# LayerNorm centering for the later layers done from the fp32 residual, with tidied bookkeeping for the degree sums and constants

A Trainium2 kernel in raw Bass, reviewed for correctness before it was run.

## The reference

~~~python
import numpy as np
import jax
import jax.numpy as jnp
def _softmax(x, axis=-1):
    return jax.nn.softmax(x, axis=axis)
def _gelu(x):
    return jax.nn.gelu(x, approximate=True)
def _silu(x):
    return jax.nn.silu(x)
def _sigmoid(x):
    return jax.nn.sigmoid(x)
def _layernorm(x, axis=-1, eps=1e-05):
    m = jnp.mean(x, axis=axis, keepdims=True)
    v = jnp.var(x, axis=axis, keepdims=True)
    return (x - m) / jnp.sqrt(v + eps)
def _scatter_add(tgt, idx, src, axis=0):
    return tgt.at[idx].add(src)
def _segment_sum(src, seg, n):
    return jax.ops.segment_sum(src, seg, n)
kernel_name = 'mk_adj_preln_d4_adj_r2_a666d0'
def setup_inputs(seed: int=0):
    np.random.seed(seed)
    _w = jnp.asarray
    def _rec_inputs():
        import jax
        import jax.numpy as jnp
        _gk = jax.random.key(seed)
        x = -0.0005207 + 1.001 * jax.random.normal(jax.random.fold_in(_gk, 1), (4096, 128), jnp.float32)
        _a = jax.random.bernoulli(jax.random.fold_in(_gk, 2), 0.00195312, (4096, 4096))
        _a = jnp.logical_or(_a, jnp.swapaxes(_a, -1, -2))
        _a = jnp.logical_or(_a, jnp.eye(4096, dtype=bool))
        _af = _a.astype(jnp.float32)
        _af = _af * jax.random.uniform(jax.random.fold_in(_gk, 3), (4096, 4096), jnp.float32, 0.05, 1)
        adj = _af
        return (x, adj)
    x, adj = _rec_inputs()
    def _L0_gnn_setup():
        import jax, jax.numpy as jnp
        import numpy as np
        N = 8192
        F_IN = 128
        F_OUT = 128
        key = jax.random.key(seed)
        k1, k2, k3, k4 = jax.random.split(key, 4)
        features = jax.random.normal(k1, (N, F_IN), dtype=jnp.float32)
        adj = jax.random.uniform(k2, (N, N), dtype=jnp.float32)
        kernel = jax.random.normal(k3, (F_IN, F_OUT), dtype=jnp.float32) * 0.02
        bias = jax.random.normal(k4, (F_OUT,), dtype=jnp.float32) * 0.02
        return {'features': features, 'adj': adj, 'kernel': kernel, 'bias': bias}
    _L0_gnn_all = _L0_gnn_setup()
    _L0_gnn_in = {k: v for k, v in _L0_gnn_all.items() if k in ('kernel', 'bias')}
    del _L0_gnn_all
    def _L1_gnn_setup():
        import jax, jax.numpy as jnp
        import numpy as np
        N = 4096
        D = 128
        key = jax.random.key(seed)
        kx, ka, kw1, kw2 = jax.random.split(key, 4)
        x = jax.random.normal(kx, (N, D), dtype=jnp.float32)
        A = jax.random.uniform(ka, (N, N), dtype=jnp.float32)
        s = 0.05
        W1 = jax.random.normal(kw1, (D, D), dtype=jnp.float32) * s
        b1 = jnp.zeros((D,), dtype=jnp.float32)
        W2 = jax.random.normal(kw2, (D, D), dtype=jnp.float32) * s
        b2 = jnp.zeros((D,), dtype=jnp.float32)
        return {'x': x, 'A': A, 'W1': W1, 'b1': b1, 'W2': W2, 'b2': b2}
    _L1_gnn_all = _L1_gnn_setup()
    _L1_gnn_in = {k: v for k, v in _L1_gnn_all.items() if k in ('W1', 'b1', 'W2', 'b2')}
    del _L1_gnn_all
    def _L2_gnn_setup():
        import jax, jax.numpy as jnp
        import numpy as np
        N = 8192
        F_IN = 128
        F_OUT = 128
        K = 3
        key = jax.random.key(seed)
        k1, k2, k3 = jax.random.split(key, 3)
        x = jax.random.normal(k1, (N, F_IN), dtype=jnp.float32)
        L_tilde = jax.random.normal(k2, (N, N), dtype=jnp.float32) / jnp.sqrt(jnp.float32(N))
        weight = jax.random.normal(k3, (K, F_IN, F_OUT), dtype=jnp.float32) * (1.0 / np.sqrt(F_IN))
        bias = jnp.zeros((F_OUT,), dtype=jnp.float32)
        return {'x': x, 'L_tilde': L_tilde, 'weight': weight, 'bias': bias}
    _L2_gnn_all = _L2_gnn_setup()
    _L2_gnn_in = {k: v for k, v in _L2_gnn_all.items() if k in ('weight', 'bias')}
    del _L2_gnn_all
    def _L3_gnn_setup():
        import jax, jax.numpy as jnp
        import numpy as np
        N, D_IN, D_OUT = (4096, 128, 128)
        key = jax.random.key(seed)
        k1, k2, k3 = jax.random.split(key, 3)
        x = jax.random.normal(k1, (N, D_IN), dtype=jnp.float32)
        adjacency_matrix = jax.random.uniform(k2, (N, N), dtype=jnp.float32)
        weight = jax.random.normal(k3, (D_IN, D_OUT), dtype=jnp.float32) * (1.0 / np.sqrt(D_IN))
        return {'x': x, 'adjacency_matrix': adjacency_matrix, 'weight': weight}
    _L3_gnn_all = _L3_gnn_setup()
    _L3_gnn_in = {k: v for k, v in _L3_gnn_all.items() if k in ('weight',)}
    del _L3_gnn_all
    return {'x': x, 'adj': adj, 'L0_gnn_kernel': _L0_gnn_in['kernel'], 'L0_gnn_bias': _L0_gnn_in['bias'], 'L1_gnn_W1': _L1_gnn_in['W1'], 'L1_gnn_b1': _L1_gnn_in['b1'], 'L1_gnn_W2': _L1_gnn_in['W2'], 'L1_gnn_b2': _L1_gnn_in['b2'], 'L2_gnn_weight': _L2_gnn_in['weight'], 'L2_gnn_bias': _L2_gnn_in['bias'], 'L3_gnn_weight': _L3_gnn_in['weight']}
def reference(x, adj, L0_gnn_kernel, L0_gnn_bias, L1_gnn_W1, L1_gnn_b1, L1_gnn_W2, L1_gnn_b2, L2_gnn_weight, L2_gnn_bias, L3_gnn_weight):
    import jax
    import jax.numpy as jnp
    def _L0_gnn_ref(features, adj, kernel, bias):
        import jax, jax.numpy as jnp
        import numpy as np
        N = 8192
        F_IN = 128
        F_OUT = 128
        xw = features @ kernel
        out = adj @ xw
        return jax.nn.relu(out + bias)
    def _L1_gnn_ref(x, A, W1, b1, W2, b2):
        import jax, jax.numpy as jnp
        import numpy as np
        N = 4096
        D = 128
        h = jax.nn.relu(jnp.matmul(A, jnp.matmul(x, W1)) + b1)
        h = jax.nn.relu(jnp.matmul(A, jnp.matmul(h, W2)) + b2)
        return h
    def _L2_gnn_ref(x, L_tilde, weight, bias):
        import jax, jax.numpy as jnp
        import numpy as np
        N = 8192
        F_IN = 128
        F_OUT = 128
        K = 3
        T_prev = x
        T_curr = L_tilde @ x
        out = T_prev @ weight[0]
        if K > 1:
            out = out + T_curr @ weight[1]
        for k in range(2, K):
            T_next = 2.0 * (L_tilde @ T_curr) - T_prev
            out = out + T_next @ weight[k]
            T_prev, T_curr = (T_curr, T_next)
        return out + bias
    def _L3_gnn_ref(x, adjacency_matrix, weight):
        import jax, jax.numpy as jnp
        import numpy as np
        N, D_IN, D_OUT = (4096, 128, 128)
        degree = jnp.sum(adjacency_matrix, axis=-1, keepdims=True)
        ax = adjacency_matrix @ x
        out = ax / degree @ weight
        return out
    h = jnp.maximum(_layernorm(x, axis=-1), 0.0)
    x = x + _L0_gnn_ref(h, adj, L0_gnn_kernel, L0_gnn_bias)
    h = jnp.maximum(_layernorm(x, axis=-1), 0.0)
    x = x + _L1_gnn_ref(h, adj, L1_gnn_W1, L1_gnn_b1, L1_gnn_W2, L1_gnn_b2)
    h = jnp.maximum(_layernorm(x, axis=-1), 0.0)
    x = x + _L2_gnn_ref(h, adj, L2_gnn_weight, L2_gnn_bias)
    h = jnp.maximum(_layernorm(x, axis=-1), 0.0)
    x = x + _L3_gnn_ref(h, adj, L3_gnn_weight)
    return x
_drawn_inputs = setup_inputs
def setup_inputs(seed=0):
    import zlib
    import numpy as np
    out = dict(_drawn_inputs(seed))
    spreads = {'L1_gnn_b1': (0.0, 0.1), 'L1_gnn_b2': (0.0, 0.505), 'L2_gnn_bias': (0.0, 0.8)}
    factors = {'L0_gnn_bias': 2.913, 'L3_gnn_weight': 8.0}
    for name, (base, spread) in spreads.items():
        noise = np.random.default_rng([zlib.crc32(name.encode()), seed]).standard_normal(out[name].shape)
        drawn = base * np.exp(spread * noise) if base else spread * noise
        out[name] = jnp.asarray(drawn.astype(out[name].dtype))
    for name, factor in factors.items():
        out[name] = (out[name] * factor).astype(out[name].dtype)
    return out
~~~

## The kernel before

This version passed the check below.

~~~python
from contextlib import ExitStack
import numpy as np
import concourse.bass as bass
from concourse import mybir
F32 = mybir.dt.float32
F32R = mybir.dt.float32r
ACT = mybir.ActivationFunctionType
ALU = mybir.AluOpType
N = 4096
P = 128
BANK = 512
SEG = 1024
SEGS = N // SEG
TILES = N // P
SUB = SEG // P
PRODUCTS = 6
EPS = 1e-5
WEIGHTS = 7
BIASES = 4
WHOLE = [15, 31]
SPLIT = [j for j in range(TILES) if j not in WHOLE]
RAW_SLOTS = 6
SPLIT_SLOTS = 5
LOADS = len(SPLIT) // RAW_SLOTS
AHEAD = 5
assert len(SPLIT) % RAW_SLOTS == 0 and len(SPLIT) % SPLIT_SLOTS == 0
assert all((j + 1) % (2 * SUB) == 0 for j in WHOLE)
SUMMED = {0: (5, 9, 13, 15, 20, 25, 28, 31), 1: (0, 3, 7, 21, 29), 2: (2, 8, 10, 14, 19, 23), 4: (4, 6, 12, 17, 22, 27, 30), 5: (1, 11, 16, 18, 24, 26)}
SUM_ENDS = (2, 5)
assert sorted(sum(SUMMED.values(), ())) == list(range(TILES))
START = -1
NORMED = (START, 0, 2, 4)
SPLIT_CENTER = (2, 4)
PLAIN = (1, 3)
NORM = [("center", 5), ("square", 10), ("variance", 12), ("weight", 12), ("deviation", 17), ("inverse_deviation", 16), ("scale", 18), ("scale_rest", 18), ("split_high", 20), ("split_low", 21)]
WEIGHT_ONLY = [("evacuate", 4), ("weight", 6), ("split_high", 11), ("split_low", 12)]
STEPS = {
    0: [("evacuate", 4), ("residual", 5)] + NORM,
    1: WEIGHT_ONLY,
    2: [("evacuate", 4), ("residual", 5), ("split_x", 6)] + NORM
       + [("diagonal", 24), ("broadcast", 28), ("normed", 31)],
    3: WEIGHT_ONLY,
    4: [("residual", 5), ("split_x", 6)] + NORM,
    5: [("copy_degree", 2), ("divide", 5)],
}
START_STEPS = {
    1: [("deviation", 4), ("inverse_deviation", 3), ("scale", 4), ("scale_rest", 4),
        ("split_high", 5), ("split_low", 5)],
    2: [("center", 1), ("square", 6), ("variance", 6), ("weight", 6), ("deviation", 10),
        ("inverse_deviation", 10), ("scale", 11), ("scale_rest", 11), ("split_high", 12),
        ("split_low", 12)],
    3: [("center", 8), ("square", 13), ("variance", 13), ("weight", 13), ("deviation", 17),
        ("inverse_deviation", 17), ("scale", 18), ("scale_rest", 19), ("split_high", 20),
        ("split_low", 20)],
}
OWN_STEPS = {
    2: [("degree", 26), ("keep_degree", 30)],
    5: [("degree", 26), ("inverse_degree", 29), ("inverse_diagonal", 30),
        ("spread_degree", 30)],
}
def steps_after(p, q, j):
    first = isinstance(q, int)
    if p == 0 and first:
        steps = [(s, START, quarter) for quarter in START_STEPS
                 for s, at in START_STEPS[quarter] if at == j]
    else:
        kind, done = (p - 1, SEGS - 1) if first else (p, q - 1)
        steps = [(s, kind, done) for s, at in STEPS[kind] if at == j]
    return steps + [(s, p, q) for s, at in OWN_STEPS.get(p, []) if at == j]
def epilogues_before(kinds, kind):
    return SEGS * sum(k in kinds for k in range(START, kind))
def build(nc, adj_tiles, x_t, weights, biases, out_t):
    ctx = ExitStack()
    with ctx:
        def sbuf(name, shape, dtype=F32):
            return ctx.enter_context(nc.sbuf_tensor(name, shape, dtype))
        def psum(name, shape):
            return ctx.enter_context(nc.psum_tensor(name, shape, F32))
        def semaphore(name):
            return ctx.enter_context(nc.semaphore(name))
        g_high = [sbuf(f"g_high{i}", [P, N], F32R) for i in range(2)]
        g_low = [sbuf(f"g_low{i}", [P, N], F32R) for i in range(2)]
        g_whole = [sbuf(f"g_whole{i}", [P, len(WHOLE) * P]) for i in range(2)]
        x = sbuf("x", [P, N])
        h2 = sbuf("h2", [P, N])
        kept = sbuf("kept", [P, len(WHOLE), N])
        raw = sbuf("raw", [P, RAW_SLOTS, SEG])
        a_high = sbuf("a_high", [P, SPLIT_SLOTS, SEG], F32R)
        a_low = sbuf("a_low", [P, SPLIT_SLOTS, SEG], F32R)
        scratch = sbuf("scratch", [P, SEG])
        h = sbuf("h", [P, SEG])
        w = sbuf("w", [P, WEIGHTS, P])
        b = sbuf("b", [P, BIASES])
        identity = sbuf("identity", [P, P])
        centering = sbuf("centering", [P, P])
        centering_r = sbuf("centering_r", [P, P], F32R)
        ones = sbuf("ones", [P, P])
        average = sbuf("average", [P, 1])
        eps = sbuf("eps", [P, 1])
        std = sbuf("std", [P, SUB])
        rstd = sbuf("rstd", [P, SUB])
        degrees = sbuf("degrees", [P, SEGS * SUB])
        inverse = sbuf("inverse", [P, SUB])
        acc = psum("acc", [P, 2, SEG])
        centered = psum("centered", [P, SEG])
        g_psum = psum("g_psum", [P, SEG])
        raw_loaded = [semaphore(f"raw_loaded{i}") for i in range(RAW_SLOTS)]
        kept_loaded = [semaphore(f"kept_loaded{i}") for i in range(len(WHOLE))]
        x_loaded = [semaphore(f"x_loaded{i}") for i in range(SEGS)]
        small_loaded = semaphore("small_loaded")
        zeroed = semaphore("zeroed")
        identity_made = semaphore("identity_made")
        constants_made = semaphore("constants_made")
        weights_made = semaphore("weights_made")
        high_ready = semaphore("high_ready")
        low_ready = semaphore("low_ready")
        tile_added = semaphore("tile_added")
        tile_used = semaphore("tile_used")
        evacuated = semaphore("evacuated")
        x_ready = semaphore("x_ready")
        x_high_ready = semaphore("x_high_ready")
        x_split = semaphore("x_split")
        center_done = semaphore("center_done")
        square_ready = semaphore("square_ready")
        relu_ready = semaphore("relu_ready")
        variance_done = semaphore("variance_done")
        std_ready = semaphore("std_ready")
        rstd_ready = semaphore("rstd_ready")
        weight_done = semaphore("weight_done")
        scaled = semaphore("scaled")
        g_high_ready = semaphore("g_high_ready")
        g_whole_ready = semaphore("g_whole_ready")
        g_ready = semaphore("g_ready")
        diagonal_ready = semaphore("diagonal_ready")
        broadcast_done = semaphore("broadcast_done")
        h2_ready = semaphore("h2_ready")
        h2_used = semaphore("h2_used")
        degree_done = semaphore("degree_done")
        degree_kept = semaphore("degree_kept")
        degree_summed = semaphore("degree_summed")
        inverse_ready = semaphore("inverse_ready")
        inverse_diagonal_ready = semaphore("inverse_diagonal_ready")
        spread_done = semaphore("spread_done")
        spread_ready = semaphore("spread_ready")
        divided = semaphore("divided")
        out_ready = semaphore("out_ready")
        out_stored = semaphore("out_stored")
        W0, W1, W2, K0, K1, K2, W3 = (w[:, i, :] for i in range(7))
        TWICE_K2, K0_LESS_K2 = K2, K0
        WEIGHT = {START: W0, 0: W1, 1: W2, 2: TWICE_K2, 3: identity[:], 4: W3}
        def columns(tensor, q, first=0, size=SEG):
            return tensor[:, bass.ds(q * SEG + first, size)]
        def each_sub(ap):
            return ap.rearrange("p (s f) -> p s f", s=SUB)
        def tile_count(p, q, j):
            return (p * SEGS + q) * TILES + j + 1
        def split_count(p, q, j):
            return (p * SEGS + q) * len(SPLIT) + SPLIT.index(j % TILES) + 1 - (
                len(SPLIT) if j < 0 else 0)
        def added_count(p, q, j):
            if j < 0:
                owner = p - 1 if isinstance(q, int) else p
                return added_count(p, q, 0) - (0 in SUMMED.get(p, ())) - sum(
                    i > j + TILES for i in SUMMED.get(owner, ()))
            before = SEGS * sum(len(SUMMED[i]) for i in range(p) if i in SUMMED)
            return before + q * len(SUMMED.get(p, ())) + sum(i <= j for i in SUMMED.get(p, ()))
        def raw_tile(j):
            return raw[:, SPLIT.index(j) % RAW_SLOTS, :]
        def whole_tile(q, j):
            return kept[:, WHOLE.index(j), bass.ds(q * SEG, SEG)]
        def wait_whole(engine, p, q, j):
            if p == 0:
                engine.wait_ge(kept_loaded[WHOLE.index(j)], 16 * (q + 1))
        def start_buffers(kind, q):
            if kind == START and q % 2:
                return acc[:, 1, :], h2[:, 2 * SEG:3 * SEG], h2[:, 3 * SEG:4 * SEG]
            return centered[:], scratch[:], h[:]
        def run_segments(engine, segment):
            for p in range(PRODUCTS):
                segment(p, 0)
                with engine.Fori(1, SEGS) as q:
                    segment(p, q)
        block = ctx.enter_context(nc.Block())
        @block.sync
        def _(sp):
            def segment(p, q):
                first = isinstance(q, int)
                for j in range(TILES):
                    source = adj_tiles[bass.ds(q * TILES + j, 1), :, :].rearrange("t p c -> (t p) c")
                    if j in WHOLE:
                        if p == 0:
                            sp.dma_start(whole_tile(q, j), source).then_inc(
                                kept_loaded[WHOLE.index(j)], 16)
                        continue
                    k = SPLIT.index(j)
                    if p or not first or k >= RAW_SLOTS:
                        before = SPLIT[k - RAW_SLOTS] - (TILES if k < RAW_SLOTS else 0)
                        owner = p - 1 if k < RAW_SLOTS and first else p
                        if before % TILES in SUMMED.get(owner, ()):
                            sp.wait_ge(tile_added, added_count(p, q, before))
                        else:
                            sp.wait_ge(low_ready, split_count(p, q, before))
                    sp.dma_start(raw_tile(j), source).then_inc(raw_loaded[k % RAW_SLOTS], 16)
            sp.dma_start(columns(x, 0), columns(x_t, 0)).then_inc(x_loaded[0], 16)
            run_segments(sp, segment)
        @block.gpsimd
        def _(pool):
            nc.gpsimd.memset(identity[:], 0.0).then_inc(zeroed, 1)
            pool.wait_ge(zeroed, 1)
            nc.gpsimd.affine_select(out=identity[:], in_=identity[:], compare_op=ALU.not_equal,
                                    fill=1.0, base=0, pattern=[[-1, P]],
                                    channel_multiplier=1).then_inc(identity_made, 1)
            with pool.Fori(0, SEGS) as q:
                pool.wait_ge(out_ready, q + 1)
                pool.dma_start(columns(out_t, q), columns(x, q)).then_inc(out_stored, 16)
                pool.wait_ge(out_stored, (q + 1) * 16)
        @block.scalar
        def _(act):
            act.dma_start(columns(x, 1), columns(x_t, 1)).then_inc(x_loaded[1], 16)
            act.dma_start(w[:], weights).then_inc(small_loaded, 16)
            act.dma_start(b[:], biases).then_inc(small_loaded, 16)
            for q in range(2, SEGS):
                act.dma_start(columns(x, q), columns(x_t, q)).then_inc(x_loaded[q], 16)
            act.wait_ge(constants_made, 1)
            nc.scalar.activation(std[:, 0:1], eps[:], ACT.Sqrt)
            def evacuate(kind, q):
                act.wait_ge(tile_used, tile_count(kind, q, TILES - 1))
                y = acc[:, q % 2, :]
                if kind == 3:
                    act.wait_ge(h2_ready, SEGS)
                    step = nc.scalar.activation(h[:], y, ACT.Copy)
                else:
                    bias = b[:, kind:kind + 1]
                    step = nc.scalar.activation(h[:] if kind == 1 else scratch[:], y, ACT.Relu, bias=bias)
                step.then_inc(evacuated, 1)
            def split_x(kind, q):
                act.wait_ge(x_ready, epilogues_before((0, 2, 4), kind) + q + 1)
                nc.scalar.activation(columns(g_high[(kind + 1) % 2], q), columns(x, q),
                                     ACT.Copy).then_inc(x_high_ready, 1)
            def square(kind, q):
                e = epilogues_before(NORMED, kind) + q
                act.wait_ge(center_done, e + 1)
                source, squared, positive = start_buffers(kind, q)
                if kind == START and q == 2:
                    act.wait_ge(g_ready, q)
                nc.scalar.activation(squared, source, ACT.Square).then_inc(square_ready, 1)
                nc.scalar.activation(positive, source, ACT.Relu).then_inc(relu_ready, 1)
            def deviation(kind, q):
                e = epilogues_before(NORMED, kind) + q
                act.wait_ge(variance_done, e + 1)
                nc.scalar.activation(std[:], start_buffers(kind, q)[0][:, 0:SUB], ACT.Sqrt,
                                     bias=eps[:]).then_inc(std_ready, 1)
            def scale(kind, q, subs=range(SUB // 2)):
                act.wait_ge(weight_done, (kind + 1) * SEGS + q + 1)
                act.wait_ge(rstd_ready, epilogues_before(NORMED, kind) + q + 1)
                if kind == START and q:
                    act.wait_ge(g_ready, q)
                for s in subs:
                    nc.scalar.activation(each_sub(scratch[:])[:, s, :], each_sub(g_psum[:])[:, s, :],
                                         ACT.Copy, scale=rstd[:, s:s + 1]).then_inc(scaled, 1)
            def scale_rest(kind, q):
                scale(kind, q, range(SUB // 2, SUB))
            def split_high(kind, q):
                if kind in NORMED:
                    act.wait_ge(scaled, SUB * (epilogues_before(NORMED, kind) + q + 1))
                    source = scratch
                else:
                    act.wait_ge(weight_done, (kind + 1) * SEGS + q + 1)
                    source = g_psum
                nc.scalar.activation(g_whole[(kind + 1) % 2][:, bass.ds(q // 2 * P, P)],
                                     source[:, SEG - P:SEG], ACT.Copy).then_inc(g_whole_ready, 1)
                nc.scalar.activation(columns(g_high[(kind + 1) % 2], q), source[:],
                                     ACT.Copy).then_inc(g_high_ready, 1)
            def diagonals(out, column):
                for s in range(SUB):
                    step = nc.scalar.activation(each_sub(out)[:, s, :], identity[:], ACT.Copy,
                                                scale=column[:, s:s + 1])
                return step
            def diagonal(kind, q):
                diagonals(columns(h2, q), rstd).then_inc(diagonal_ready, 1)
            def inverse_diagonal(kind, q):
                act.wait_ge(inverse_ready, q + 1)
                diagonals(scratch[:], inverse).then_inc(inverse_diagonal_ready, 1)
            def copy_degree(kind, q):
                act.wait_ge(spread_done, q + 1)
                nc.scalar.activation(h[:], centered[:], ACT.Copy).then_inc(spread_ready, 1)
            steps = dict(evacuate=evacuate, split_x=split_x, square=square, deviation=deviation, scale=scale,
                         scale_rest=scale_rest, split_high=split_high,
                         diagonal=diagonal, inverse_diagonal=inverse_diagonal,
                         copy_degree=copy_degree)
            def split_tile(p, q, j):
                k = SPLIT.index(j)
                act.wait_ge(raw_loaded[k % RAW_SLOTS], 16 * ((p * SEGS + q) * LOADS + k // RAW_SLOTS + 1))
                if p or not isinstance(q, int) or k >= SPLIT_SLOTS:
                    before = SPLIT[k - SPLIT_SLOTS] - (TILES if k < SPLIT_SLOTS else 0)
                    act.wait_ge(tile_used, tile_count(p, q, before))
                nc.scalar.activation(a_high[:, k % SPLIT_SLOTS, :], raw_tile(j),
                                     ACT.Copy).then_inc(high_ready, 1)
            def segment(p, q):
                for j in range(TILES):
                    if j in SPLIT and (p or not isinstance(q, int) or j >= AHEAD):
                        split_tile(p, q, j)
                    for step, kind, done in steps_after(p, q, j):
                        if step in steps:
                            steps[step](kind, done)
            square(START, 0)
            for j in range(2):
                split_tile(0, 0, j)
            deviation(START, 0)
            square(START, 1)
            scale(START, 0)
            scale_rest(START, 0)
            split_high(START, 0)
            for j in range(2, AHEAD):
                split_tile(0, 0, j)
            act.wait_ge(weights_made, 2)
            run_segments(act, segment)
            copy_degree(PRODUCTS - 1, SEGS - 1)
        @block.vector
        def _(dve):
            nc.vector.memset(ones[:], 1.0)
            nc.vector.memset(average[:], 1.0 / P)
            nc.vector.memset(eps[:], EPS)
            dve.wait_ge(identity_made, 1)
            nc.vector.tensor_scalar(centering[:], identity[:], 1.0 / P, None,
                                    ALU.subtract).then_inc(constants_made, 1)
            dve.wait_ge(constants_made, 1)
            nc.vector.tensor_copy(centering_r[:], centering[:])
            dve.wait_ge(small_loaded, 32)
            nc.vector.tensor_tensor(K0_LESS_K2, K0, K2, ALU.subtract).then_inc(weights_made, 1)
            dve.wait_ge(weights_made, 1)
            nc.vector.tensor_scalar(TWICE_K2, K2, 2.0, None, ALU.mult).then_inc(weights_made, 1)
            def residual(kind, q):
                if kind == 4:
                    dve.wait_ge(tile_used, tile_count(kind, q, TILES - 1))
                    step = nc.vector.scalar_tensor_tensor(columns(x, q), acc[:, q % 2, :], b[:, 3:4],
                                                          columns(x, q), ALU.add, ALU.add)
                else:
                    dve.wait_ge(evacuated, kind * SEGS + q + 1)
                    step = nc.vector.tensor_tensor(columns(x, q), columns(x, q), scratch[:], ALU.add)
                step.then_inc(x_ready, 1)
            def split_x(kind, q):
                dve.wait_ge(x_high_ready, epilogues_before(SPLIT_CENTER, kind) + q + 1)
                nc.vector.tensor_tensor(columns(g_low[(kind + 1) % 2], q), columns(x, q),
                                        columns(g_high[(kind + 1) % 2], q).bitcast(F32),
                                        ALU.subtract).then_inc(x_split, 1)
            def inverse_deviation(kind, q):
                e = epilogues_before(NORMED, kind) + q
                dve.wait_ge(std_ready, e + 1)
                if kind == START and q:
                    dve.wait_ge(scaled, SUB * q)
                nc.vector.reciprocal(rstd[:], std[:]).then_inc(rstd_ready, 1)
                dve.wait_ge(rstd_ready, e + 1)
            def split_low(kind, q):
                dve.wait_ge(g_high_ready, (kind + 1) * SEGS + q + 1)
                source = scratch if kind in NORMED else g_psum
                nc.vector.tensor_tensor(columns(g_low[(kind + 1) % 2], q), source[:],
                                        columns(g_high[(kind + 1) % 2], q).bitcast(F32),
                                        ALU.subtract).then_inc(g_ready, 1)
            def normed(kind, q):
                dve.wait_ge(broadcast_done, q + 1)
                nc.vector.tensor_tensor(columns(h2, q), h[:], centered[:], ALU.mult).then_inc(h2_ready, 1)
            def keep_degree(p, q):
                dve.wait_ge(degree_done, SUM_ENDS.index(p) * SEGS + q + 1)
                mine = degrees[:, bass.ds(q * SUB, SUB)]
                if p == 2:
                    step = nc.vector.tensor_copy(mine, g_psum[:, 0:SUB])
                else:
                    dve.wait_ge(degree_kept, SEGS + q)
                    step = nc.vector.tensor_tensor(mine, mine, g_psum[:, 0:SUB], ALU.add)
                step.then_inc(degree_kept, 1)
            def inverse_degree(p, q):
                dve.wait_ge(degree_done, SUM_ENDS.index(p) * SEGS + q + 1)
                nc.vector.tensor_tensor(inverse[:], degrees[:, bass.ds(q * SUB, SUB)],
                                        centered[:, 0:SUB], ALU.add).then_inc(degree_summed, 1)
                dve.wait_ge(degree_summed, q + 1)
                nc.vector.reciprocal(inverse[:], inverse[:]).then_inc(inverse_ready, 1)
            def divide(p, q):
                dve.wait_ge(tile_used, tile_count(p, q, TILES - 1))
                dve.wait_ge(spread_ready, q + 1)
                nc.vector.tensor_tensor(scratch[:], acc[:, q % 2, :], h[:],
                                        ALU.mult).then_inc(divided, 1)
                dve.wait_ge(divided, q + 1)
                nc.vector.tensor_tensor(columns(x, q), columns(x, q), scratch[:],
                                        ALU.add).then_inc(out_ready, 1)
            def add_tile(p, q, j):
                mine = SUMMED[p]
                if j in WHOLE:
                    wait_whole(dve, p, q, j)
                tile = whole_tile(q, j) if j in WHOLE else raw_tile(j)
                sums = acc[:, 1 - q % 2, :] if p == 3 else columns(h2, q)
                if p in (0, 3, 4) and j == mine[0]:
                    if p == 3:
                        dve.wait_ge(evacuated, 3 * SEGS + q)
                    if p == 4:
                        dve.wait_ge(h2_used, q + 1)
                    step = nc.vector.tensor_copy(sums, tile)
                else:
                    dve.wait_ge(tile_added, added_count(p, q, j) - 1)
                    out = sums
                    if p in SUM_ENDS and j == mine[-1]:
                        out = scratch[:]
                        if p < 5 or isinstance(q, int):
                            dve.wait_ge(g_ready, (p + 1) * SEGS + q)
                    step = nc.vector.tensor_tensor(out, sums, tile, ALU.add)
                step.then_inc(tile_added, 1)
            steps = dict(residual=residual, split_x=split_x, inverse_deviation=inverse_deviation, split_low=split_low,
                         normed=normed, keep_degree=keep_degree,
                         inverse_degree=inverse_degree, divide=divide)
            def split_tile(p, q, j):
                dve.wait_ge(high_ready, split_count(p, q, j))
                slot = SPLIT.index(j) % SPLIT_SLOTS
                nc.vector.tensor_tensor(a_low[:, slot, :], raw_tile(j), a_high[:, slot, :].bitcast(F32),
                                        ALU.subtract).then_inc(low_ready, 1)
            def segment(p, q):
                for j in range(TILES):
                    if j in SPLIT and (p or not isinstance(q, int) or j >= AHEAD):
                        split_tile(p, q, j)
                    if j in SUMMED.get(p, ()):
                        add_tile(p, q, j)
                    for step, kind, done in steps_after(p, q, j):
                        if step in steps:
                            steps[step](kind, done)
            for j in range(2):
                split_tile(0, 0, j)
            inverse_deviation(START, 0)
            split_low(START, 0)
            for j in range(2, AHEAD):
                split_tile(0, 0, j)
            run_segments(dve, segment)
            divide(PRODUCTS - 1, SEGS - 1)
        @block.tensor
        def _(pe):
            pe.wait_ge(constants_made, 1)
            def halves(out, lhsT, rhs, start=True, stop=True):
                for s in range(0, SEG, BANK):
                    last = nc.tensor.matmul(out[:, s:s + BANK], lhsT, rhs(s), start=start, stop=stop)
                return last
            def center(kind, q):
                e = epilogues_before(NORMED, kind) + q
                if kind > START or q > 1:
                    pe.wait_ge(std_ready, e if kind > START else q - 1)
                out = start_buffers(kind, q)[0]
                if kind in SPLIT_CENTER:
                    pe.wait_ge(x_split, epilogues_before(SPLIT_CENTER, kind) + q + 1)
                    for part in (g_high[(kind + 1) % 2], g_low[(kind + 1) % 2]):
                        last = halves(out, centering_r[:], lambda s: columns(part, q, s, BANK),
                                      start=part is g_high[(kind + 1) % 2],
                                      stop=part is g_low[(kind + 1) % 2])
                else:
                    if kind == START:
                        pe.wait_ge(x_loaded[q], 16)
                    else:
                        pe.wait_ge(x_ready, epilogues_before((0, 2, 4), kind) + q + 1)
                    last = halves(out, centering[:], lambda s: columns(x, q, s, BANK))
                last.then_inc(center_done, 1)
            def variance(kind, q):
                e = epilogues_before(NORMED, kind) + q
                pe.wait_ge(square_ready, e + 1)
                pe.wait_ge(relu_ready, e + 1)
                out, squared, _ = start_buffers(kind, q)
                for s in range(SUB):
                    last = nc.tensor.matmul(out[:, s:s + 1], squared[:, s * P:s * P + P], average[:],
                                            start=True, stop=True)
                last.then_inc(variance_done, 1)
            def weight(kind, q):
                if kind in PLAIN:
                    pe.wait_ge(evacuated, kind * SEGS + q + 1)
                if kind == START and q:
                    pe.wait_ge(scaled, SUB * q)
                source = start_buffers(kind, q)[2]
                for s in range(SUB):
                    rows = g_psum[:, s * P:s * P + P]
                    if kind == 3:
                        last = nc.tensor.transpose(rows, source[:, s * P:s * P + P], identity[:])
                    else:
                        last = nc.tensor.matmul(rows, source[:, s * P:s * P + P], WEIGHT[kind],
                                                start=True, stop=True)
                last.then_inc(weight_done, 1)
            def broadcast(kind, q):
                pe.wait_ge(diagonal_ready, q + 1)
                halves(centered, ones[:], lambda s: columns(h2, q, s, BANK)).then_inc(broadcast_done, 1)
            def degree(p, q):
                pe.wait_ge(tile_added, added_count(p, q, SUMMED[p][-1]))
                if p == 5 and isinstance(q, int):
                    pe.wait_ge(std_ready, SEGS * len(NORMED))
                out = centered if p == 5 else g_psum
                for s in range(SUB):
                    last = nc.tensor.matmul(out[:, s:s + 1], scratch[:, s * P:s * P + P], ones[:, 0:1],
                                            start=True, stop=True)
                last.then_inc(degree_done, 1)
            def spread_degree(p, q):
                pe.wait_ge(inverse_diagonal_ready, q + 1)
                halves(centered, ones[:], lambda s: scratch[:, s:s + BANK]).then_inc(spread_done, 1)
            steps = dict(center=center, variance=variance, weight=weight, broadcast=broadcast,
                         degree=degree, spread_degree=spread_degree)
            def segment(p, q):
                first = isinstance(q, int)
                y = acc[:, q % 2, :]
                for j in range(TILES):
                    if first and j % SUB == 0:
                        pe.wait_ge(g_ready, p * SEGS + j // SUB + 1)
                    if j in WHOLE:
                        wait_whole(pe, p, q, j)
                        tile = whole_tile(q, j)
                        i = WHOLE.index(j)
                        step = halves(y, g_whole[p % 2][:, i * P:i * P + P],
                                      lambda s: tile[:, s:s + BANK],
                                      start=False, stop=j == TILES - 1)
                    else:
                        slot = SPLIT.index(j) % SPLIT_SLOTS
                        high = g_high[p % 2][:, j * P:j * P + P]
                        low = g_low[p % 2][:, j * P:j * P + P]
                        pe.wait_ge(low_ready, split_count(p, q, j))
                        for part, a, g in ((0, a_high, high), (1, a_low, high), (2, a_high, low)):
                            for s in range(0, SEG, BANK):
                                step = nc.tensor.matmul(y[:, s:s + BANK], g, a[:, slot, s:s + BANK],
                                                        start=j == 0 and part == 0, stop=False)
                    step.then_inc(tile_used, 1)
                    if p in (3, 4) and j == 0:
                        pe.wait_ge(h2_ready, q + 1)
                        step = halves(y, K1 if p == 3 else K0_LESS_K2,
                                      lambda s: columns(h2, q, s, BANK), start=False, stop=False)
                        if p == 4:
                            step.then_inc(h2_used, 1)
                    for step, kind, done in steps_after(p, q, j):
                        if step in steps:
                            steps[step](kind, done)
            center(START, 0)
            center(START, 1)
            variance(START, 0)
            pe.wait_ge(weights_made, 2)
            weight(START, 0)
            variance(START, 1)
            weight(START, 1)
            run_segments(pe, segment)
def kernel(x, adj, L0_gnn_kernel, L0_gnn_bias, L1_gnn_W1, L1_gnn_b1, L1_gnn_W2, L1_gnn_b2,
           L2_gnn_weight, L2_gnn_bias, L3_gnn_weight):
    import concourse.bacc as bacc
    from concourse.bass_utils import run_bass_kernel_spmd
    nc = bacc.Bacc("TRN2", target_bir_lowering=False, num_devices=1)
    arrays = {}
    def give(name, array):
        arrays[name] = np.ascontiguousarray(array)
        return nc.dram_tensor(name, arrays[name].shape, F32, kind="ExternalInput").ap()
    tiles = np.asarray(adj).reshape(SEGS, SEG, TILES, P).transpose(0, 2, 3, 1)
    adj_tiles = give("adj_tiles", tiles.reshape(SEGS * TILES, P, SEG))
    x_t = give("x_t", np.asarray(x).T)
    chebyshev = np.asarray(L2_gnn_weight)
    matrices = [L0_gnn_kernel, L1_gnn_W1, L1_gnn_W2, chebyshev[0], chebyshev[1], chebyshev[2], L3_gnn_weight]
    weights = give("weights", np.stack([np.asarray(m) for m in matrices], axis=1))
    vectors = [L0_gnn_bias, L1_gnn_b1, L1_gnn_b2, L2_gnn_bias]
    biases = give("biases", np.stack([np.asarray(v) for v in vectors], axis=1))
    out_t = nc.dram_tensor("out_t", (P, N), F32, kind="ExternalOutput").ap()
    build(nc, adj_tiles, x_t, weights, biases, out_t)
    result = run_bass_kernel_spmd(nc, [arrays], core_ids=[0])
    return np.ascontiguousarray(result.results[0]["out_t"].T)
~~~

## The change

The change drops the separate high/low split of `x` that fed the centering matmul for epilogue kinds 2 and 4. All normalised kinds now center straight from the fp32 `x` with the fp32 `centering` matrix, as kinds START and 0 already did. The `split_x` steps on the scalar and vector engines go, with their two semaphores and `centering_r`. The degree-sum code loses branches no product reaches, and `SUMMED` gains an explicit empty entry for product 3.

~~~diff
--- before.py
+++ after.py
@@ -24,24 +24,26 @@
 LOADS = len(SPLIT) // RAW_SLOTS
 AHEAD = 5
 assert len(SPLIT) % RAW_SLOTS == 0 and len(SPLIT) % SPLIT_SLOTS == 0
 assert all((j + 1) % (2 * SUB) == 0 for j in WHOLE)
-SUMMED = {0: (5, 9, 13, 15, 20, 25, 28, 31), 1: (0, 3, 7, 21, 29), 2: (2, 8, 10, 14, 19, 23), 4: (4, 6, 12, 17, 22, 27, 30), 5: (1, 11, 16, 18, 24, 26)}
+SUMMED = {0: (5, 9, 13, 15, 20, 25, 28, 31), 1: (0, 3, 7, 21, 29), 2: (2, 8, 10, 14, 19, 23),
+          3: (), 4: (4, 6, 12, 17, 22, 27, 30), 5: (1, 11, 16, 18, 24, 26)}
 SUM_ENDS = (2, 5)
 assert sorted(sum(SUMMED.values(), ())) == list(range(TILES))
 START = -1
 NORMED = (START, 0, 2, 4)
-SPLIT_CENTER = (2, 4)
 PLAIN = (1, 3)
-NORM = [("center", 5), ("square", 10), ("variance", 12), ("weight", 12), ("deviation", 17), ("inverse_deviation", 16), ("scale", 18), ("scale_rest", 18), ("split_high", 20), ("split_low", 21)]
+NORM = [("center", 5), ("square", 10), ("variance", 12), ("weight", 12), ("deviation", 17),
+        ("inverse_deviation", 16), ("scale", 18), ("scale_rest", 18), ("split_high", 20),
+        ("split_low", 21)]
 WEIGHT_ONLY = [("evacuate", 4), ("weight", 6), ("split_high", 11), ("split_low", 12)]
 STEPS = {
     0: [("evacuate", 4), ("residual", 5)] + NORM,
     1: WEIGHT_ONLY,
-    2: [("evacuate", 4), ("residual", 5), ("split_x", 6)] + NORM
+    2: [("evacuate", 4), ("residual", 5)] + NORM
        + [("diagonal", 24), ("broadcast", 28), ("normed", 31)],
     3: WEIGHT_ONLY,
-    4: [("residual", 5), ("split_x", 6)] + NORM,
+    4: [("residual", 5)] + NORM,
     5: [("copy_degree", 2), ("divide", 5)],
 }
 START_STEPS = {
     1: [("deviation", 4), ("inverse_deviation", 3), ("scale", 4), ("scale_rest", 4),
@@ -92,9 +94,8 @@
         w = sbuf("w", [P, WEIGHTS, P])
         b = sbuf("b", [P, BIASES])
         identity = sbuf("identity", [P, P])
         centering = sbuf("centering", [P, P])
-        centering_r = sbuf("centering_r", [P, P], F32R)
         ones = sbuf("ones", [P, P])
         average = sbuf("average", [P, 1])
         eps = sbuf("eps", [P, 1])
         std = sbuf("std", [P, SUB])
@@ -117,10 +118,8 @@
         tile_added = semaphore("tile_added")
         tile_used = semaphore("tile_used")
         evacuated = semaphore("evacuated")
         x_ready = semaphore("x_ready")
-        x_high_ready = semaphore("x_high_ready")
-        x_split = semaphore("x_split")
         center_done = semaphore("center_done")
         square_ready = semaphore("square_ready")
         relu_ready = semaphore("relu_ready")
         variance_done = semaphore("variance_done")
@@ -159,12 +158,12 @@
                 len(SPLIT) if j < 0 else 0)
         def added_count(p, q, j):
             if j < 0:
                 owner = p - 1 if isinstance(q, int) else p
-                return added_count(p, q, 0) - (0 in SUMMED.get(p, ())) - sum(
-                    i > j + TILES for i in SUMMED.get(owner, ()))
-            before = SEGS * sum(len(SUMMED[i]) for i in range(p) if i in SUMMED)
-            return before + q * len(SUMMED.get(p, ())) + sum(i <= j for i in SUMMED.get(p, ()))
+                return added_count(p, q, 0) - (0 in SUMMED[p]) - sum(
+                    i > j + TILES for i in SUMMED[owner])
+            before = SEGS * sum(len(SUMMED[i]) for i in range(p))
+            return before + q * len(SUMMED[p]) + sum(i <= j for i in SUMMED[p])
         def raw_tile(j):
             return raw[:, SPLIT.index(j) % RAW_SLOTS, :]
         def whole_tile(q, j):
             return kept[:, WHOLE.index(j), bass.ds(q * SEG, SEG)]
@@ -195,9 +194,9 @@
                     k = SPLIT.index(j)
                     if p or not first or k >= RAW_SLOTS:
                         before = SPLIT[k - RAW_SLOTS] - (TILES if k < RAW_SLOTS else 0)
                         owner = p - 1 if k < RAW_SLOTS and first else p
-                        if before % TILES in SUMMED.get(owner, ()):
+                        if before % TILES in SUMMED[owner]:
                             sp.wait_ge(tile_added, added_count(p, q, before))
                         else:
                             sp.wait_ge(low_ready, split_count(p, q, before))
                     sp.dma_start(raw_tile(j), source).then_inc(raw_loaded[k % RAW_SLOTS], 16)
@@ -232,12 +231,8 @@
                 else:
                     bias = b[:, kind:kind + 1]
                     step = nc.scalar.activation(h[:] if kind == 1 else scratch[:], y, ACT.Relu, bias=bias)
                 step.then_inc(evacuated, 1)
-            def split_x(kind, q):
-                act.wait_ge(x_ready, epilogues_before((0, 2, 4), kind) + q + 1)
-                nc.scalar.activation(columns(g_high[(kind + 1) % 2], q), columns(x, q),
-                                     ACT.Copy).then_inc(x_high_ready, 1)
             def square(kind, q):
                 e = epilogues_before(NORMED, kind) + q
                 act.wait_ge(center_done, e + 1)
                 source, squared, positive = start_buffers(kind, q)
@@ -283,9 +278,9 @@
                 diagonals(scratch[:], inverse).then_inc(inverse_diagonal_ready, 1)
             def copy_degree(kind, q):
                 act.wait_ge(spread_done, q + 1)
                 nc.scalar.activation(h[:], centered[:], ACT.Copy).then_inc(spread_ready, 1)
-            steps = dict(evacuate=evacuate, split_x=split_x, square=square, deviation=deviation, scale=scale,
+            steps = dict(evacuate=evacuate, square=square, deviation=deviation, scale=scale,
                          scale_rest=scale_rest, split_high=split_high,
                          diagonal=diagonal, inverse_diagonal=inverse_diagonal,
                          copy_degree=copy_degree)
             def split_tile(p, q, j):
@@ -323,10 +318,8 @@
             nc.vector.memset(eps[:], EPS)
             dve.wait_ge(identity_made, 1)
             nc.vector.tensor_scalar(centering[:], identity[:], 1.0 / P, None,
                                     ALU.subtract).then_inc(constants_made, 1)
-            dve.wait_ge(constants_made, 1)
-            nc.vector.tensor_copy(centering_r[:], centering[:])
             dve.wait_ge(small_loaded, 32)
             nc.vector.tensor_tensor(K0_LESS_K2, K0, K2, ALU.subtract).then_inc(weights_made, 1)
             dve.wait_ge(weights_made, 1)
             nc.vector.tensor_scalar(TWICE_K2, K2, 2.0, None, ALU.mult).then_inc(weights_made, 1)
@@ -338,13 +331,8 @@
                 else:
                     dve.wait_ge(evacuated, kind * SEGS + q + 1)
                     step = nc.vector.tensor_tensor(columns(x, q), columns(x, q), scratch[:], ALU.add)
                 step.then_inc(x_ready, 1)
-            def split_x(kind, q):
-                dve.wait_ge(x_high_ready, epilogues_before(SPLIT_CENTER, kind) + q + 1)
-                nc.vector.tensor_tensor(columns(g_low[(kind + 1) % 2], q), columns(x, q),
-                                        columns(g_high[(kind + 1) % 2], q).bitcast(F32),
-                                        ALU.subtract).then_inc(x_split, 1)
             def inverse_deviation(kind, q):
                 e = epilogues_before(NORMED, kind) + q
                 dve.wait_ge(std_ready, e + 1)
                 if kind == START and q:
@@ -358,18 +346,14 @@
                                         columns(g_high[(kind + 1) % 2], q).bitcast(F32),
                                         ALU.subtract).then_inc(g_ready, 1)
             def normed(kind, q):
                 dve.wait_ge(broadcast_done, q + 1)
-                nc.vector.tensor_tensor(columns(h2, q), h[:], centered[:], ALU.mult).then_inc(h2_ready, 1)
+                nc.vector.tensor_tensor(columns(h2, q), h[:], centered[:],
+                                        ALU.mult).then_inc(h2_ready, 1)
             def keep_degree(p, q):
                 dve.wait_ge(degree_done, SUM_ENDS.index(p) * SEGS + q + 1)
-                mine = degrees[:, bass.ds(q * SUB, SUB)]
-                if p == 2:
-                    step = nc.vector.tensor_copy(mine, g_psum[:, 0:SUB])
-                else:
-                    dve.wait_ge(degree_kept, SEGS + q)
-                    step = nc.vector.tensor_tensor(mine, mine, g_psum[:, 0:SUB], ALU.add)
-                step.then_inc(degree_kept, 1)
+                nc.vector.tensor_copy(degrees[:, bass.ds(q * SUB, SUB)],
+                                      g_psum[:, 0:SUB]).then_inc(degree_kept, 1)
             def inverse_degree(p, q):
                 dve.wait_ge(degree_done, SUM_ENDS.index(p) * SEGS + q + 1)
                 nc.vector.tensor_tensor(inverse[:], degrees[:, bass.ds(q * SUB, SUB)],
                                         centered[:, 0:SUB], ALU.add).then_inc(degree_summed, 1)
@@ -387,12 +371,10 @@
                 mine = SUMMED[p]
                 if j in WHOLE:
                     wait_whole(dve, p, q, j)
                 tile = whole_tile(q, j) if j in WHOLE else raw_tile(j)
-                sums = acc[:, 1 - q % 2, :] if p == 3 else columns(h2, q)
-                if p in (0, 3, 4) and j == mine[0]:
-                    if p == 3:
-                        dve.wait_ge(evacuated, 3 * SEGS + q)
+                sums = columns(h2, q)
+                if p in (0, 4) and j == mine[0]:
                     if p == 4:
                         dve.wait_ge(h2_used, q + 1)
                     step = nc.vector.tensor_copy(sums, tile)
                 else:
@@ -403,9 +385,9 @@
                         if p < 5 or isinstance(q, int):
                             dve.wait_ge(g_ready, (p + 1) * SEGS + q)
                     step = nc.vector.tensor_tensor(out, sums, tile, ALU.add)
                 step.then_inc(tile_added, 1)
-            steps = dict(residual=residual, split_x=split_x, inverse_deviation=inverse_deviation, split_low=split_low,
+            steps = dict(residual=residual, inverse_deviation=inverse_deviation, split_low=split_low,
                          normed=normed, keep_degree=keep_degree,
                          inverse_degree=inverse_degree, divide=divide)
             def split_tile(p, q, j):
                 dve.wait_ge(high_ready, split_count(p, q, j))
@@ -415,9 +397,9 @@
             def segment(p, q):
                 for j in range(TILES):
                     if j in SPLIT and (p or not isinstance(q, int) or j >= AHEAD):
                         split_tile(p, q, j)
-                    if j in SUMMED.get(p, ()):
+                    if j in SUMMED[p]:
                         add_tile(p, q, j)
                     for step, kind, done in steps_after(p, q, j):
                         if step in steps:
                             steps[step](kind, done)
@@ -439,22 +421,14 @@
             def center(kind, q):
                 e = epilogues_before(NORMED, kind) + q
                 if kind > START or q > 1:
                     pe.wait_ge(std_ready, e if kind > START else q - 1)
-                out = start_buffers(kind, q)[0]
-                if kind in SPLIT_CENTER:
-                    pe.wait_ge(x_split, epilogues_before(SPLIT_CENTER, kind) + q + 1)
-                    for part in (g_high[(kind + 1) % 2], g_low[(kind + 1) % 2]):
-                        last = halves(out, centering_r[:], lambda s: columns(part, q, s, BANK),
-                                      start=part is g_high[(kind + 1) % 2],
-                                      stop=part is g_low[(kind + 1) % 2])
+                if kind == START:
+                    pe.wait_ge(x_loaded[q], 16)
                 else:
-                    if kind == START:
-                        pe.wait_ge(x_loaded[q], 16)
-                    else:
-                        pe.wait_ge(x_ready, epilogues_before((0, 2, 4), kind) + q + 1)
-                    last = halves(out, centering[:], lambda s: columns(x, q, s, BANK))
-                last.then_inc(center_done, 1)
+                    pe.wait_ge(x_ready, epilogues_before((0, 2, 4), kind) + q + 1)
+                halves(start_buffers(kind, q)[0], centering[:],
+                       lambda s: columns(x, q, s, BANK)).then_inc(center_done, 1)
             def variance(kind, q):
                 e = epilogues_before(NORMED, kind) + q
                 pe.wait_ge(square_ready, e + 1)
                 pe.wait_ge(relu_ready, e + 1)
@@ -546,9 +520,10 @@
     tiles = np.asarray(adj).reshape(SEGS, SEG, TILES, P).transpose(0, 2, 3, 1)
     adj_tiles = give("adj_tiles", tiles.reshape(SEGS * TILES, P, SEG))
     x_t = give("x_t", np.asarray(x).T)
     chebyshev = np.asarray(L2_gnn_weight)
-    matrices = [L0_gnn_kernel, L1_gnn_W1, L1_gnn_W2, chebyshev[0], chebyshev[1], chebyshev[2], L3_gnn_weight]
+    matrices = [L0_gnn_kernel, L1_gnn_W1, L1_gnn_W2, chebyshev[0], chebyshev[1], chebyshev[2],
+                L3_gnn_weight]
     weights = give("weights", np.stack([np.asarray(m) for m in matrices], axis=1))
     vectors = [L0_gnn_bias, L1_gnn_b1, L1_gnn_b2, L2_gnn_bias]
     biases = give("biases", np.stack([np.asarray(v) for v in vectors], axis=1))
     out_t = nc.dram_tensor("out_t", (P, N), F32, kind="ExternalOutput").ap()
~~~

## The check

The check is the build for the chip, then a run in the instruction-level simulator with its race detector on. The run must end, and the outputs must be finite and agree with the reference within bounds. The ways it can end:

A. it passes
B. a data race: two accesses to the same memory (SBUF, PSUM or DRAM) that nothing orders, a PSUM bank conflict among them
C. a semaphore race: a wait that different increments can meet, or an increment or clear that is not ordered with a wait and can change what the wait sees
D. deadlock or hang: instructions wait on each other for ever, whether the build finds the cycle, the simulator stops, or the run times out
E. NaN or inf turns up in an output or on the way
F. wrong values: finite, but they differ from the reference by more than the check allows
G. a read of memory that was never written or still holds another tile's data, or an access out of bounds
H. the build refuses the kernel: no space, an operand or instruction that the hardware rules do not allow, or a check of the builder such as low-precision accumulation
I. the chip stops the program with an error

## The review, before the run

The main risk is that two handshakes disappear. Formerly the chain was DVE `residual` → ACT `split_x` → DVE `split_x` → PE `center`. Now it is `residual` → `center` through `x_ready`. Every hazard the longer chain closed has to be closed again.

**Counts on `x_ready`.** Only `residual` increments it, once per segment for kinds 0, 2 and 4. `epilogues_before((0, 2, 4), kind) + q + 1` gives 5..8 for kind 2 and 9..12 for kind 4. DVE is the sole producer, so no other increment can meet the wait.

**`centered` (PSUM).**
- `center(2, q)` overwrites what `normed(2, q-1)` reads at j=31. `residual(2, q)` follows that read in DVE order, at j=5 of the next segment, and its `x_ready` is what PE waits for.
- ACT's `square` and `deviation` reads are covered by `pe.wait_ge(std_ready, e ...)`, with e = 8+q for kind 2 and 12+q for kind 4.

**`scratch` and `h`.**
- `square(2, q)` overwrites the `scratch` that `residual(2, q)` reads. ACT waits `center_done`, which follows `x_ready`, so the order is transitive.
- For kind 4 the earlier reader is `split_low(4, q-1)`, which precedes `residual(4, q)` on DVE.
- `h` is last read by `weight` on PE before `center`, or by `normed` on DVE before `residual`. Both are covered.

**`acc`.** For kind 4 DVE reads `acc[:, q % 2, :]` in `residual`. PE rewrites that half two segments later, after `center(4, q)` has waited `x_ready`. For (5,1) the reader is `residual(4,3)`, and `center(4,3)` runs in (5,0).

**`g_psum`.** `keep_degree(2, q)` reads it at j=30. `weight(2, q)` comes at j=12 of the next segment, after PE has seen `residual(2, q)`. ACT's `scale` reads precede the `square_ready` that `variance` waits on.

**`g_high`, `g_low`.** These lose an early writer and a PE reader. `split_high` still follows `weight_done`, which PE raises after all matmuls of product kind-1, the last readers of that buffer. Each column is still written before the next product's `g_ready` wait.

**`h2`.** `diagonal(2, q)` overwrites the sums of segment q. ACT no longer waits `x_ready`, but `scale` waits `rstd_ready`, which DVE raises after its last add for that segment.

**`x` itself.** DVE writes x(q) in `residual(2, q)` and reads it in `residual(4, q)`. Between them DVE waits `std_ready`, which depends on `center_done` and hence on that `x_ready`. `divide(5, q)` is ordered the same way and also waits product 5's `tile_used`, so PE's `center` read is over.

**Deadlock.** PE at j=5 used to need ACT and DVE at j=6. It now needs DVE at j=5, which for kind 2 needs ACT's `evacuate` at j=4. ACT's tile 5 needs only tile 0 used. This is kind 0's existing pattern and strictly looser than before.

**Constants.** The removed `dve.wait_ge(constants_made, 1)` protected only the copy into `centering_r`. ACT and PE still wait `constants_made`.

**Bookkeeping.**
- `SUMMED[owner]` with owner -1 would be a KeyError. `owner = p - 1` needs `first` and k < RAW_SLOTS, and the guard `if p or not first or k >= RAW_SLOTS` then forces p > 0.
- `len(SUMMED[3])` is 0, as the old default gave, so every `added_count` is unchanged.
- `add_tile` is never called for p=3, so the dropped branch was dead.
- `keep_degree` appears only in `OWN_STEPS[2]`, so the dropped p≠2 branch was dead too. `degree_kept` is now never waited on, which is harmless.
- No reference to `SPLIT_CENTER`, `x_split`, `x_high_ready` or `centering_r` remains.

**Numerics and build.** The fp32 matmul on `x` with the symmetric `centering` is the form already used for kind 0. Each half fills one 512-column bank, which the Trainium skill (PSUM page) gives as the limit for one matmul. Accuracy should be no worse than with the split.

The place that deserves least trust is `center` for kinds 2 and 4, because one wait now carries what three did. Traced buffer by buffer, it holds.

A 94%, B 3%, C 0.5%, D 0.5%, E 0.3%, F 0.7%, G 0.3%, H 0.5%, I 0.2%.

Forecast: A

## The result

The version passed the check.

## Why

The version holds because the shorter chain `residual` → `center`, together with the waits that were kept, meets each ordering duty of the old split chain. The result shown is a pass. Every slip below is reasoned from code and not run.

**The new wait.** PE now reads `x` directly after `pe.wait_ge(x_ready, epilogues_before((0, 2, 4), kind) + q + 1)`. Only DVE's `residual` raises `x_ready`, four times for each of kinds 0, 2 and 4. The wait asks for 5..8 in kind 2 and 9..12 in kind 4, so each value means that exact segment is written. Keeping the old base, `epilogues_before(SPLIT_CENTER, kind)`, on the new semaphore would have given 1..4 and 5..8. Kind 0 or kind 2 would already have met those, and `center` would have raced with `residual` on `x`.

**The new reader of `x`.** PE replaces the two `split_x` steps on ACT and DVE as the reader that feeds the centering for kinds 2 and 4, so later writes of the same columns must follow PE's read.
- `residual(4, q)` begins with `dve.wait_ge(tile_used, tile_count(kind, q, TILES - 1))`. PE raises that count long after `center(2, q)`.
- `divide(5, q)` waits `tile_used` of product 5. `center(4, 3)` runs at j=5 of segment (5,0), and `divide(5, 3)` waits for the end of (5,3).

**`centered`.** `normed(2, q-1)` reads it on DVE at j=31 of one segment. `residual(2, q)` comes at j=5 of the following segment on the same engine, and its `x_ready` is what `center(2, q)` waits for. ACT's earlier reads are closed by the kept `std_ready` wait, at 8+q and 12+q. Dropping that wait along with the split would have removed the line that states this order outright.

**`acc`.** For kind 4, DVE reads `acc[:, q % 2, :]` at j=5 of the next segment, and PE starts on that half one segment later. PE has passed `center(4, q)` by then. For kind 2 the reader is ACT's `evacuate`. It is ordered through `evacuated`, `residual` and `x_ready`.

**`scratch`, `h` and `h2`.** ACT lost its own wait on `x_ready`. `square` waits `center_done`, which PE raises after it has seen `x_ready`, so the order carries over. `diagonal(2, q)` follows `rstd_ready`, which DVE raises after the sums of segment q are finished.

**`g_high` and `g_low`.** `split_high` still comes after `weight_done`. PE raises that after the last matmul that used the same buffer, in product kind-1. What is lost is an early write of each buffer and the readers of that write.

**Bookkeeping.** `SUMMED[p]` now indexes directly, which is safe because of `3: ()`. Without that entry product 3 would have raised a KeyError during the build. The owner index -1 is shut out by `if p or not first or k >= RAW_SLOTS`. The branches removed for p=3 in `add_tile` and for p≠2 in `keep_degree` were unreachable.

**PSUM groups and numerics.** Each half is now one matmul with `start=True, stop=True` into one bank, the form kind 0 already used in the version that passed before. The pass puts the output within bounds.

The evidence does not settle how large the error is, whether it shrank, or whether the kernel became faster or slower. Nor does a pass show which of two overlapping orderings is the one the race detector used.

## On a chip

The pass leaves open how the chip rounds the fp32 centering matmul and what the change does to run time; nothing shown settles either. Ordering between instructions of one engine also matters there: the Trainium skill (VectorE: DVE Perf Modes) reports stale same-engine reads where no semaphore stands between two consecutive Vector instructions, and no chip run of this kernel is shown.

## The review in hindsight

The forecast was right. The deciding step was to list the hazards that the removed handshakes had closed and to find the wait that closes each one now, through `x_ready` or another wait that stayed. It used real counts ("5..8 for kind 2 and 9..12 for kind 4") and followed the transitive path through `center_done` for ACT. It also checked the later accesses of `x`, and for `divide` it noted that PE's `center` read is over.

There is one small gap. The `acc` paragraph covers only kind 4. For kind 2 the reader is ACT's `evacuate`, and the chain through `evacuated` needed a line of its own. The remark that `degree_kept` is "now never waited on" is right, and it was already so in effect: the only wait on it stood in a branch that was already unreachable. The gap does not affect the forecast.

## What to carry to other kernels

When a change removes a middle stage between a producer and a consumer, list every buffer whose reuse that stage ordered, and find the remaining wait for each, including waits that reach an engine only through another one. When a consumer moves to a different semaphore, recompute the wait value from that semaphore's own producers, since a base that was right for the old one may already be met. When an operand gets a new reader on another engine, check the next writer of that operand as well as the previous one.
